# A change to a kernel

A Trainium2 kernel in Tile. Each change is traced through the code before it is run; then its result is given, and at the end why.

## The inputs

The reference program's inputs, by name, type and shape:

~~~text
x: float32 [4, 96, 64, 64]
L0_conv_ln_g: float32 [2, 96]
L0_conv_ln_b: float32 [2, 96]
L0_conv_in_w: float32 [2, 96, 384]
L0_conv_conv_w: float32 [2, 192, 4]
L0_conv_conv_b: float32 [2, 192]
L0_conv_xproj_w: float32 [2, 192, 38]
L0_conv_dt_w: float32 [2, 6, 192]
L0_conv_dt_b: float32 [2, 192]
L0_conv_A_log: float32 [2, 192, 16]
L0_conv_Dp: float32 [2, 192]
L0_conv_out_w: float32 [2, 192, 96]
L0_conv_gp_w: float32 [96, 96]
L0_conv_gp_b: float32 [96]
L0_conv_fus_w: float32 [96, 192]
L0_conv_fus_b: float32 [96]
L0_conv_bn_g: float32 [96]
L0_conv_bn_b: float32 [96]
L1_conv_norm_w: float32 [96]
L1_conv_in_proj_w: float32 [643, 96]
L1_conv_conv_w: float32 [448, 4]
L1_conv_conv_b: float32 [448]
L1_conv_dt_bias: float32 [3]
L1_conv_A_log: float32 [3]
L1_conv_D: float32 [3]
L1_conv_gnorm_w: float32 [192]
L1_conv_out_proj_w: float32 [96, 192]
L2_conv_ln_g: float32 [2, 96]
L2_conv_ln_b: float32 [2, 96]
L2_conv_in_w: float32 [2, 96, 384]
L2_conv_conv_w: float32 [2, 192, 4]
L2_conv_conv_b: float32 [2, 192]
L2_conv_xproj_w: float32 [2, 192, 38]
L2_conv_dt_w: float32 [2, 6, 192]
L2_conv_dt_b: float32 [2, 192]
L2_conv_A_log: float32 [2, 192, 16]
L2_conv_Dp: float32 [2, 192]
L2_conv_out_w: float32 [2, 192, 96]
L2_conv_gp_w: float32 [96, 96]
L2_conv_gp_b: float32 [96]
L2_conv_fus_w: float32 [96, 192]
L2_conv_fus_b: float32 [96]
L2_conv_bn_g: float32 [96]
L2_conv_bn_b: float32 [96]
L3_conv_conv_w: float32 [96, 1, 7, 7]
L3_conv_conv_b: float32 [96]
L3_conv_ln_g: float32 [96]
L3_conv_ln_b: float32 [96]
L3_conv_w1: float32 [96, 384]
L3_conv_b1: float32 [384]
L3_conv_w2: float32 [384, 96]
L3_conv_b2: float32 [96]
L3_conv_layer_scale: float32 [96, 1, 1]
~~~

## The kernel

This version passes the check below. Parts that the changes do not touch are left out, as marked.

~~~python
from contextlib import ExitStack
import numpy as np
import concourse.bass as bass
import concourse.tile as tile
from concourse import mybir
from concourse.bass import ds
from concourse.masks import make_identity
from concourse._compat import with_exitstack
F32 = mybir.dt.float32
AF = mybir.ActivationFunctionType
ALU = mybir.AluOpType
AX = mybir.AxisListType
PSUM = bass.MemoryType.PSUM
DRAM = bass.MemoryType.DRAM
B, C, HH, WW = 4, 96, 64, 64
L = HH * WW
P = 128
T = 512
# ... lines 19 to 24 left out
QUART = 32
HALFP = P // 2
HALVES = (slice(0, HALFP), slice(HALFP, P))
HEIGHT = P // NST
NQU = QUART // HEIGHT
GS = 2
STEP = 2 * T
NS = L // STEP
D0 = (0, 128, 64)
DI = 192
# ... lines 35 to 38 left out
Q = 128
# ... lines 40 to 45 left out
PE_ROWS = 4
HID = 4 * C
class Consts:
    def __init__(self, tc, pool):
# ... lines 50 to 53 left out
        make_identity(nc, self.ident)
        self.center = pool.tile([C, C], F32, name="center")
        nc.vector.tensor_scalar(self.center, self.ident[:C, :C], -1.0 / C, None, ALU.add)
        self.mean = pool.tile([C, C], F32, name="mean")
        nc.vector.memset(self.mean, 1.0 / C)
        self.eps = pool.tile([P, 1], F32, name="eps")
        nc.vector.memset(self.eps, EPS)
IN_ORDER = mybir.DependencyInfo(mybir.DependencyClass.NoSync, mybir.DependencyReason.DATA)
class Tables:
    def __init__(self, tc):
        self.tc, self.scalar = tc, tc.nc.scalar
        self.loaded = self.scalar.preload_act_table_set(EXP_LN)
        self.last = self.loaded
    def _behind(self, ins, first):
        order = mybir.DependencyInfo(mybir.DependencyClass.NoSync, mybir.DependencyReason.DATA)
        self.tc.add_manual_dep(ins.ins, first.ins.name, order, reason="table set")
    def exp_ln(self, out, in_, func, **kw):
        self.last = self.scalar.activation(out, in_, func, **kw)
        self._behind(self.last, self.loaded)
    def other(self, out, in_, func, back=True, **kw):
        ins = self.scalar.activation(out, in_, func, **kw)
        self._behind(ins, self.loaded)
        self._behind(ins, self.last)
        self.last = ins
        if not back:
            self.loaded = ins
            return
        self.loaded = self.scalar.preload_act_table_set(EXP_LN)
        self._behind(self.loaded, ins)
def rsqrt(act, out, in_, eps):
    act.exp_ln(out, in_, AF.Ln, bias=eps)
    act.exp_ln(out, out, AF.Exp, scale=-0.5)
def layernorm(nc, k, pools, src, dst, g, b, tag="ln"):
    work, psum = pools
    pc = psum.tile([P, T], F32, tag=tag, name="pc")[:C]
    nc.tensor.matmul(pc, lhsT=k.center, rhs=src, start=True, stop=True)
    sq = work.tile([C, T], F32, name="sq")
    nc.scalar.activation(sq, pc, AF.Square)
    pv = psum.tile([P, T], F32, tag=tag, name="pv")[:C]
    nc.tensor.matmul(pv, lhsT=k.mean, rhs=sq, start=True, stop=True)
    rs = work.tile([C, T], F32, name="rs")
# ... lines 95 to 107 stand in the diff
    if c == 0:
        nc.vector.memset(h[:C, 0:3], 0.0)
    else:
        nc.scalar.copy(h[:C, 0:3], h[:C, STEP : STEP + 3])
    def bank(name):
        return psum.tile([P, T], F32, tag="mm", name=name)
    centered, roots = [], []
    for n in range(2):
# ... lines 116 to 122 stand in the diff
        centered.append((pc, sq))
        yield
# ... lines 125 to 131 stand in the diff
    into = [h[:C, ds(3 + n * T, T)] for n in range(2)]
    for n in range(2):
        nc.vector.tensor_tensor(into[n], centered[n][0], roots[n], ALU.mult)
    yield
    for n in range(2):
        nc.scalar.activation(
            into[n], into[n], AF.Identity, bias=wt["ln"][:, 1:2], scale=wt["ln"][:, 0:1]
        )
    yield
    x = made["x"] = work.tile([P, 3, T], F32, name="x", bufs=2)
    for j in range(3):
        pu = bank("pu")
        for tap in range(4):
            kk = C + 1 if tap == 3 else C
            for i in range(2):
                nc.tensor.matmul(
                    pu[HALFP * i : HALFP * (i + 1)],
                    lhsT=wt["conv"][:kk, tap, D0[j] : D0[j] + HALFP],
                    rhs=h[:kk, ds(i * T + tap, T)], start=(tap == 0), stop=(tap == 3),
                )
            if tap == 3:
                nc.scalar.copy(x[:, j], pu)
                if j == 2:
                    k.act.other(x, x, AF.Silu)
            yield
    z = made["z"] = work.tile([P, 3, T], F32, name="z", bufs=2)
    def gate(j):
        pz = bank("pz")
        for i in range(2):
            nc.tensor.matmul(
                pz[HALFP * i : HALFP * (i + 1)],
                lhsT=wt["in"][:, DIN + D0[j] : DIN + D0[j] + HALFP],
                rhs=h[:C, ds(3 + i * T, T)], start=True, stop=True,
            )
        nc.scalar.copy(z[:, j], pz)
    gate(0)
    yield
    dbl = work.tile([P, T], F32, name="dbl")
    pd = bank("pd")
    for j in range(3):
        for i in range(2):
            half = ds(HALFP * i, HALFP)
            nc.tensor.matmul(
                pd[half], lhsT=wt["xproj"][half, j], rhs=x[half, j], start=(j == 0), stop=(j == 2),
            )
        if j == 2:
            nc.scalar.activation(dbl, pd, AF.Identity, bias=wt["one"])
        yield
    rows = dram.tile([P, T], F32, name="rows")
    nc.sync.dma_start(rows, dbl)
    gate(1)
# ... lines 183 to 243 stand in the diff
    store(2)
# ... lines 245 to 265 stand in the diff
        self.fuse, self.spread_out, self.reload = fuse
        self.work, self.state, self.psum = pools
        nc = tc.nc
# ... lines 269 to 275 stand in the diff
                self.tc.nc.sync.dma_start(g[name][:, i], src)
    def b_or_c(self, g, which):
        return g["made"]["bc"][:, which]
    def spread(self, g):
        nc = self.tc.nc
        g["bs"] = self.psum.tile([P, GS, T], F32, tag="bs", name="bs", bufs=2)
        if g["dma"]:
            self.exps(g, g["bs"])
            g["terms"] = g["bs"], g["du"]
            return
        for i in range(GS):
            rows = ds(HALFP * i, HALFP)
            nc.tensor.matmul(
                g["bs"][:, i], lhsT=self.sel["du"][rows, g["half"], g["q"]],
                rhs=g["made"]["du"][rows, g["j"]], start=True, stop=True,
            )
        g["terms"] = g["da"], g["bs"]
    def product(self, g):
        if g["dma"]:
            self.tc.nc.gpsimd.tensor_tensor(g["du"], g["du"], self.b_or_c(g, 0), ALU.mult)
    def exps(self, g, out):
        n = g["n"]
        self.k.act.exp_ln(out, g["da"], AF.Exp, scale=g["wt"]["a"][:, g["j"], n : n + 1])
    def decay(self, g):
        if not g["dma"]:
            self.exps(g, g["da"])
    def scan(self, g):
        nc = self.tc.nc
        c, j = g["c"], g["j"]
        da, dbx = g["terms"]
        if not g["dma"]:
            nc.vector.tensor_tensor(dbx, dbx, self.b_or_c(g, 0), ALU.mult)
        hs = self.state.tile([P, GS, T], F32, name="hs", bufs=4)
        n = g["n"]
        init = 0.0 if c == 0 else self.carry[:, j, n : n + 1]
        out, da, dbx = (x.rearrange("p i t -> p (i t)") for x in (hs, da, dbx))
        nc.vector.tensor_tensor_scan(out, da, dbx, init, ALU.mult, ALU.add)
        g["hs"] = hs
    def after(self, g):
        nc, hs = self.tc.nc, g["hs"]
        g["hc"] = self.state.tile([P, GS, T], F32, name="hc", bufs=5)
        nc.gpsimd.tensor_tensor(g["hc"], hs, self.b_or_c(g, 1), ALU.mult)
# ... lines 318 to 320 left out
    def sums(self, g, other):
        nc = self.tc.nc
        q, j, made = g["q"], g["j"], g["made"]
        if q == 0:
            made["py"] = self.psum.tile([P, T], F32, tag="py", name="py", bufs=1)
        py = made["py"]
        for x in (other, g):
            for i in range(GS):
                nc.tensor.matmul(
                    py[ds(HALFP * i + QUART * x["half"], QUART)], lhsT=self.sel["sum"][:, q],
                    rhs=x["hc"][:, i], start=(q == 0), stop=(q == NQU - 1),
                )
    def skip(self, g):
        made, j = g["made"], g["j"]
        self.tc.nc.tensor.matmul(
            made["py"], lhsT=g["wt"]["d"][:, j], rhs=made["x"][:, j], start=False, stop=False
        )
    def close(self, g):
        j, made = g["j"], g["made"]
        if j == 0:
            made["y"] = self.work.tile([P, 3, T], F32, name="y", bufs=2)
        self.tc.nc.vector.tensor_tensor(made["y"][:, j], made["py"], made["z"][:, j], ALU.mult)
    def project(self, g, i, *parts):
        nc = self.tc.nc
        half = ds(HALFP * i, HALFP)
        for j in parts:
            if j is None:
                self.po = self.psum.tile([P, T], F32, tag="po", name="po", bufs=1)[:C]
                lhsT, rhs = g["wt"]["of_x"], self.tokens(g, i)
            else:
                lhsT, rhs = g["wt"]["out"][half, j], g["made"]["y"][half, j]
            nc.tensor.matmul(self.po, lhsT=lhsT, rhs=rhs, start=(j is None), stop=(j == 2))
    def keep(self, g, i):
        xs = self.tokens(g, i)
        if g["sub"] == 0:
            self.tc.nc.scalar.copy(xs, self.po)
        else:
            self.fuse(g, i, xs, self.po)
    def run(self, steps, wts, front, first, later):
        units = [(j, q, p) for j in range(3) for q in range(NQU) for p in range(2)]
        made = [first] + [{} for _ in steps[1:]]
# ... lines 362 to 368 stand in the diff
        total, each = len(groups), len(units)
        fronts = []
        traced = self.tc.nc.cur_bb.bb.instructions
        last = {}
        for n in range(-LEAD, total + 26):
            start = len(traced)
            if (n + LEAD) % each == 0 and (step := (n + LEAD) // each + 1) < len(steps):
                fronts.append((n, front(step, made[step])))
            def at(lag):
                return groups[n - lag] if 0 <= n - lag < total else None
            for stage, lag in (
                (self.load, -5), (self.spread, -1), (self.decay, -2), (self.after, 1),
                (self.product, -2),
            ):
                if g := at(lag):
                    stage(g)
            if g := at(0):
                self.scan(g)
            if (g := at(4)) and g["last"]:
                self.close(g)
            def completed(*stages):
                for lag, what, i, subs, *rest in stages:
                    if (g := at(lag)) and g["last"] and g["j"] == 2 and g["sub"] in subs:
                        what(g, i, *rest)
            completed(
                (22, self.keep, 1, (0, 1)), (23, self.spread_out, 1, (1,)), (24, self.reload, 1, (1,)),
                (15, self.keep, 0, (0, 1)), (16, self.spread_out, 0, (1,)),
            )
            for began, parts in fronts:
                for _ in range(PACE.get(n - began, 0)):
                    next(parts, None)
            if later and n >= later[0][0]:
                if next(later[0][1], True):
                    later.pop(0)
            for lag, j in SKIP:
                if (g := at(lag)) and g["last"] and g["j"] == j:
                    self.skip(g)
            if (g := at(3)) and g["half"]:
                self.sums(g, at(4))
            completed(
# ... lines 409 to 412 left out
            for ins in traced[start:]:
                if ins.engine not in self.engines:
                    continue
                if ins.engine in last:
                    self.tc.add_manual_dep(ins, last[ins.engine].name, IN_ORDER, reason="order")
                last[ins.engine] = ins
def mamba_weights(nc, act, ident, wpool, w, sub, wt):
    def load(name, shape):
        wt[name] = wpool.tile(shape, F32, name=f"w_{name}{sub}")
# ... lines 422 to 428 left out
    nc.vector.tensor_tensor(
        conv[:C], conv[:C], wt["in"][:, None, :DIN].to_broadcast([C, 4, DIN]), ALU.mult
# ... lines 431 to 434 left out
    for half in HALVES:
        nc.sync.dma_start(xp[half, :, :nb], w["xproj"][sub, :HALFP, :, :nb])
        nc.sync.dma_start(xp[half, :, QUART : QUART + NST], w["xproj"][sub, :HALFP, :, nb:])
    wt["dt"] = wpool.tile([P, DIN], F32, name=f"w_dt{sub}")
    nc.vector.memset(wt["dt"], 0.0)
    for b in range(2):
        nc.sync.dma_start(wt["dt"][HALFP * b : HALFP * b + RANK + 1], w["dt"][sub])
    yield
    d = wpool.tile([P, 3, 1], F32, name=f"w_d{sub}")
    for half in HALVES:
        nc.sync.dma_start(d[half, :, 0], w["d"][sub, :HALFP])
    yield
    wt["d"] = wpool.tile([P, 3, P], F32, name=f"w_dd{sub}")
    nc.vector.tensor_tensor(
        wt["d"], ident[:, None].to_broadcast([P, 3, P]), d.to_broadcast([P, 3, P]), ALU.mult
    )
    wt["a"] = wpool.tile([P, 3, HALFP // HEIGHT], F32, name=f"w_a{sub}")
    for s in range(NST):
        nc.sync.dma_start(
            wt["a"][s * HEIGHT : (s + 1) * HEIGHT],
            w["a"][sub, :HALFP, :, s].rearrange("(n d) j -> d j n", d=HEIGHT),
# ... lines 456 to 459 left out
    for half in HALVES:
        nc.sync.dma_start(wt["out"][half], w["out"][sub, :HALFP])
    yield
    act.exp_ln(wt["a"], wt["a"], AF.Exp)
# ... lines 464 to 466 left out
def mamba_fusion(ctx: ExitStack, tc, k, src, dst, w):
    nc = tc.nc
    one = ctx.enter_context(tc.tile_pool(name="m1", bufs=1))
    chunks = []
    def fetch(parts=1):
# ... lines 472 to 474 left out
        chunks.append(one.tile([C, STEP], F32, name="X", bufs=5))
        for i in range(parts):
            t = ds(i * STEP // parts, STEP // parts)
            nc.sync.dma_start(
                chunks[n][:, t], src[n // NS, :, ds(n % NS * STEP + i * STEP // parts, STEP // parts)]
            )
    fetch(2)
    work = ctx.enter_context(tc.tile_pool(name="mwork", bufs=1))
    state = ctx.enter_context(tc.tile_pool(name="mstate", bufs=3))
    psum = ctx.enter_context(tc.tile_pool(name="mps", bufs=2, space=PSUM))
    dram = ctx.enter_context(tc.tile_pool(name="mdram", bufs=3, space=DRAM))
    one7 = one.tile([P, 1], F32, name="one7")
    nc.gpsimd.memset(one7, 0.0)
    for q in range(0, P // QUART, 2):
        nc.gpsimd.affine_select(
            out=one7, in_=one7, compare_op=ALU.not_equal, fill=1.0, base=-(QUART * q + RANK),
            pattern=[[0, 1]], channel_multiplier=1,
        )
    h = one.tile([C + 1, STEP + 3], F32, name="h")
    nc.vector.memset(h[C : C + 1], 1.0)
    sel = {
        "du": one.tile([P, 2, NQU, P], F32, name="seldu"),
        "sum": one.tile([P, NQU, QUART], F32, name="selsum"),
    }
    nc.gpsimd.memset(sel["du"], 0.0)
    for b in range(2):
        nc.gpsimd.affine_select(
            out=sel["du"], in_=sel["du"], compare_op=ALU.not_equal, fill=1.0, base=-HALFP * b,
            pattern=[[-QUART, 2], [-HEIGHT, NQU], [0, NST], [-1, HEIGHT]], channel_multiplier=1,
        )
    for q in range(NQU):
        pq = psum.tile([P, T], F32, tag="mm", name="pq")[:, :QUART]
        nc.tensor.transpose(pq, sel["du"][:QUART, 0, q], k.ident[:QUART, :QUART])
        nc.vector.tensor_copy(sel["sum"][:, q], pq)
    sums, means, squares = (one.tile([C, B * NT], F32, name=n) for n in ("sums", "means", "sqs"))
    def fuse(g, i, xs, po):
        n = g["b"] * NT + 2 * g["c"] + i
        b = g["b"]
        nc.scalar.activation(
            xs, po, AF.Identity, bias=gb[:, b : b + 1], accum_out=sums[:, n : n + 1]
        )
    def tokens(g, i):
        return chunks[g["b"] * NS + g["c"]][:, ds(i * T, T)]
    def spread_out(g, i):
# ... lines 519 to 525 stand in the diff
        nc.sync.dma_start(dst[g["b"], :, ds(g["c"] * STEP + i * T, T)], xs)
    def reload(g, i):
        fetch()
    fus = one.tile([C, 2, C], F32, name="fus")
    vec = one.tile([C, 4], F32, name="vec")
    wts = [{"one": one7, "of_x": k.ident[:C, :C]}, {"one": one7}]
    for _ in mamba_weights(nc, k.act, k.ident, one, w, 0, wts[0]):
        pass
    carry = one.tile([P, 3, HALFP // HEIGHT], F32, name="carry")
    steps = [(b, sub, c) for b in range(B) for sub in range(2) for c in range(NS)]
    parts = one.tile([C, B, NT], F32, name="parts")
    def front(n, made):
        b, sub, c = steps[n]
        pooled = None if sub else parts[:, b]
        return mamba_front(
            tc, k, chunks[b * NS + c], (work, psum, dram), wts[sub], pooled, c, h, made
        )
    for _ in range(4):
        fetch()
    gsum = one.tile([C, B], F32, name="gsum")
    gp = one.tile([C, B], F32, name="gp")
    gb = one.tile([C, B], F32, name="gb")
    gpw = one.tile([C, C], F32, name="gpw")
    made = {}
    for _ in front(0, made):
        pass
    def other_weights():
        yield from mamba_weights(nc, k.act, k.ident, one, w, 1, wts[1])
        nc.sync.dma_start(gpw, w["gp_wT"])
        nc.sync.dma_start(fus, w["fus_wT"].rearrange("(q c) o -> c q o", q=2))
        nc.sync.dma_start(vec, w["vecs"])
        yield
    def folded():
        wts[1]["of_x"] = fus[:, 0]
# ... lines 560 to 566 stand in the diff
            nc.scalar.copy(wts[1]["out"][:, j], pw)
            yield
    def pooled_rows(b):
        at = slice(b, b + 1)
        nc.vector.reduce_sum(gsum[:, at], parts[:, b], axis=AX.X)
        yield
        pg = psum.tile([P, T], F32, tag="po", name="pg", bufs=1)[:C, :1]
        nc.tensor.matmul(pg, lhsT=gpw, rhs=gsum[:, at], start=True, stop=True)
        nc.scalar.activation(gp[:, at], pg, AF.Relu, bias=vec[:, 0:1], scale=1.0 / L)
        yield
        pg = psum.tile([P, T], F32, tag="po", name="pg", bufs=1)[:C, :1]
        nc.tensor.matmul(pg, lhsT=fus[:, 1], rhs=gp[:, at], start=True, stop=True)
        nc.scalar.activation(gb[:, at], pg, AF.Identity, bias=vec[:, 1:2])
    each = 3 * HALFP // HEIGHT
    later = [(each, other_weights()), (2 * each - 2, folded())] + [
        ((2 * b * NS + NS) * each - 2, pooled_rows(b)) for b in range(B)
    ]
    Scan(tc, k, tokens, (work, state, psum), sel, carry, (fuse, spread_out, reload)).run(
        steps, wts, front, made, later
    )
    norm = k.norms.pop()
    n = 1.0 / (B * NT)
    mv = one.tile([C, 3], F32, name="mv")
    mean, var, between = (mv[:, i : i + 1] for i in range(3))
    nc.vector.reduce_sum(mean, sums, axis=AX.X)
    nc.vector.tensor_scalar_mul(mean, mean, n / T)
    nc.vector.tensor_scalar_add(means, means, mean)
    nc.vector.tensor_tensor(means, means, means, ALU.mult)
    nc.vector.reduce_sum(between, means, axis=AX.X)
    nc.vector.reduce_sum(var, squares, axis=AX.X)
    nc.vector.scalar_tensor_tensor(var, between, float(T), var, ALU.mult, ALU.add)
    sc, sh = norm[:, 0:1], norm[:, 1:2]
    k.act.exp_ln(sc, var, AF.Ln, scale=n / T, bias=k.eps[:C])
    k.act.exp_ln(sc, sc, AF.Exp, scale=-0.5)
    nc.vector.tensor_tensor(sc, sc, vec[:, 2:3], ALU.mult)
    nc.vector.tensor_tensor(sh, mean, sc, ALU.mult)
    nc.vector.tensor_tensor(sh, vec[:, 3:4], sh, ALU.subtract)
    return sc, sh
PIECES = (
    (0, 0, 96, 0, 0), (0, 96, 128, 1, 0), (1, 0, 64, 1, 32), (1, 64, 128, 2, 0), (2, 0, 32, 2, 64),
    (2, 32, 128, 3, 0),
# ... lines 608 to 610 left out
class Ssd:
    def __init__(self, ctx, tc, k, src, dst, w):
# ... lines 613 to 615 left out
        one = self.one = ctx.enter_context(tc.tile_pool(name="s1", bufs=1))
        self.work = ctx.enter_context(tc.tile_pool(name="swork", bufs=2))
# ... lines 618 to 632 left out
        nc.vector.tensor_scalar(
            self.mask[:, :, 0], self.tri, 1.0, 1e30, ALU.subtract, ALU.mult
# ... lines 635 to 647 left out
    def weights_of(self, w):
# ... lines 649 to 656 left out
        nc.vector.tensor_tensor(conv, conv, xs[:, None].to_broadcast([C, 4, DI]), ALU.mult)
# ... lines 658 to 673 left out
        k.act.exp_ln(self.a[:, 0], self.ad[:, 0], AF.Exp)
# ... lines 675 to 681 left out
        for j, rows, n, of in (
            (0, slice(0, P), slice(0, P), 0), (1, low, low, 1), (2, up, low, 0), (3, low, up, 0),
            (3, up, up, 2),
        ):
            nc.sync.dma_start(self.opw[rows, j], w["out"][n, of])
            nc.sync.dma_start(gn[rows, j : j + 1], w["gnorm"][n, of : of + 1])
        for j in range(4):
            nc.vector.tensor_scalar(
                self.opw[:, j], self.opw[:, j], gn[:, j : j + 1], 0.25, ALU.mult, ALU.mult
            )
    def bank(self, tag):
        bufs = {"front": 3, "out": 1}.get(tag, 2)
        return self.psum.tile([P, T], F32, tag=tag, name=tag, bufs=bufs)
    def begin(self):
        nc, k = self.nc, self.k
        rest = self.xn[1][:C]
        for c in range(NT):
            nc.sync.dma_start(self.X[:, ds(c * T, T)], self.raw[0, :, ds(c * T, T)])
            nc.sync.dma_start(rest[:, ds(PAD + c * T, T)], self.res[0, :, ds(c * T, T)])
            if c == 1:
                yield
        self.batch = 0
        rows = self.dram.tile([NH, L], F32, name="dtrows")
        sq, pd = {}, {}
        for n in range(NT + 4):
            if 0 <= (c := n - 4):
                row = self.work.tile([C, T], F32, tag="nsq", name="dtrow")[:NH]
                nc.scalar.copy(row, pd.pop(c))
                nc.scalar.dma_start(rows[:, ds(c * T, T)], row)
            if n < NT:
                x = self.X[:, ds(n * T, T)]
                nc.scalar.activation(x, x, AF.Identity, bias=self.bn[1], scale=self.bn[0])
                nc.vector.tensor_tensor(x, x, rest[:, ds(PAD + n * T, T)], ALU.add)
                sq[n] = self.work.tile([C, T], F32, tag=("nx", "nr")[n % 2], name="sq")
                nc.scalar.activation(sq[n], x, AF.Square)
            if 0 <= (c := n - 1) < NT:
                pv = self.bank("front")[:C]
                nc.tensor.matmul(pv, lhsT=k.mean, rhs=sq[c], start=True, stop=True)
                rsqrt(k.act, sq[c], pv, self.eps)
            if 0 <= (c := n - 2) < NT:
                xn = self.xn[0][:C, ds(PAD + c * T, T)]
                nc.vector.scalar_tensor_tensor(
                    xn, self.X[:, ds(c * T, T)], self.norm, sq.pop(c), ALU.mult, ALU.mult
                )
            if 0 <= (c := n - 3) < NT:
                pd[c] = self.step_rows(0, c)
        return rows
    def rmsnorm(self, b):
# ... lines 730 to 736 left out
        def affine(n, g):
            x = g["x"]
            nc.scalar.activation(x, x, AF.Identity, bias=self.bn[1], scale=self.bn[0])
        def residual(n, g):
            nc.vector.tensor_tensor(g["x"], g["x"], g["res"], ALU.add)
        def squared(n, g):
            g["sq"] = self.work.tile([C, T], F32, name="nsq")
            nc.scalar.activation(g["sq"], g["x"], AF.Square)
            nc.scalar.dma_start(self.src[b, :, ds(n * T, T)], g["x"])
        def mean(n, g):
            g["pv"] = self.bank("front")[:C]
            nc.tensor.matmul(g["pv"], lhsT=k.mean, rhs=g["sq"], start=True, stop=True)
        def root(n, g):
            rsqrt(k.act, g["sq"], g["pv"], self.eps)
        def scaled(n, g):
            xn = self.xn[0][:C, ds(PAD + n * T, T)]
            nc.vector.scalar_tensor_tensor(xn, g["x"], self.norm, g["sq"], ALU.mult, ALU.mult)
# ... lines 754 to 785 left out
    def step_rows(self, o, c):
        pd = self.bank("front")[:NH]
# ... lines 788 to 792 left out
    def step_sizes(self, rows):
        nc, k = self.nc, self.k
        n = NQ * NH
        x, ua, lg = (
            self.work.tile([n, Q], F32, tag=m, name=m, bufs=1) for m in ("dtx", "ua", "row")
# ... lines 798 to 801 left out
        nc.scalar.activation(ua, x, AF.Abs)
        lo = self.work.tile([C, T], F32, tag="nsq", name="lo")[:n, :Q]
        k.act.exp_ln(ua, ua, AF.Exp, scale=-1.0)
        k.act.exp_ln(lg, ua, AF.Ln, bias=1.0)
        nc.scalar.activation(lo, ua, AF.Identity, bias=1.0)
        yield
        nc.vector.tensor_scalar_max(x, x, 0.0)
        nc.vector.scalar_tensor_tensor(lo, lo, 1.0, ua, ALU.subtract, ALU.subtract, reverse1=True)
        yield
        nc.gpsimd.tensor_tensor(x, x, lg, ALU.add)
        nc.gpsimd.tensor_tensor(x, x, lo, ALU.add)
        yield
        yield
        pt = self.bank("front")[:, :n]
        nc.tensor.transpose(pt, x, k.ident[:n, :n])
        yield
        self.dt = self.work.tile([P, n], F32, name="dt")
        nc.vector.tensor_copy(self.dt, pt)
        yield
    def decays(self, r):
        nc, k, dt = self.nc, self.k, self.dt
        n = NQ * NH
        da, dac, dec, edac, wt, ndac, whole = (
            self.work.tile([P, n], F32, name=m)
            for m in ("da", "dac", "dec", "edac", "wt", "ndac", "whole")
        )
        coef = self.work.tile([P, NQ, 3, NH], F32, name="coef")
        nc.vector.tensor_tensor(
            da.rearrange("p (c h) -> p c h", h=NH), dt.rearrange("p (c h) -> p c h", h=NH),
            self.a.to_broadcast([P, NQ, NH]), ALU.mult,
        )
        yield
        ps = self.bank("front")
        nc.tensor.matmul(ps[:, :n], lhsT=self.tri[:, r], rhs=da, start=True, stop=True)
        nc.tensor.matmul(ps[:, n : 2 * n], lhsT=self.ones, rhs=da, start=True, stop=True)
# ... lines 837 to 840 left out
        k.act.exp_ln(dec, whole, AF.Exp)
        k.act.exp_ln(edac, dac, AF.Exp)
        nc.gpsimd.tensor_tensor(wt, whole, dac, ALU.subtract)
        pt = self.bank("front")[:n, :Q]
        nc.tensor.transpose(pt, dac, k.ident)
        yield
        row = self.work.tile([n, Q], F32, name="row", bufs=1)
        nc.vector.tensor_copy(row, pt)
        k.act.exp_ln(wt, wt, AF.Exp)
# ... lines 850 to 856 left out
        nc.vector.tensor_tensor(coef[:, :, 1], by_chunk[1], by_chunk[0], ALU.mult)
        nc.vector.tensor_copy(coef[:, :, 2], self.ad[:, 1:2].to_broadcast([P, NQ, NH]))
        return dict(ndac=ndac, dec=dec, edac=edac, coef=coef, rows=rows)
    def prelude(self, b, o, r):
        if r == 0:
            if (b, o) == (0, 0):
                rows = yield from self.begin()
                yield
            else:
                rows = yield from self.rmsnorm(b) if o == 0 else self.turn()
            self.ready.add((b, o))
            yield from self.step_sizes(rows)
        self.seq[b, o, r] = yield from self.decays(r)
# ... lines 870 to 877 left out
    def front(self, b, o, r, blk, made, following):
# ... lines 879 to 882 left out
        def at(age, what, *args):
            plan.setdefault(age, []).append((what, args))
        held = {}
# ... lines 886 to 889 left out
        def channels(c):
            p = held["x", c] = self.bank("front")[:, :DI]
# ... lines 892 to 896 left out
        def biased(c):
            nc.vector.tensor_tensor(made["x"][:, c], held.pop(("x", c)), self.xbias, ALU.add)
        def project(i):
            q, (t0, n) = i // 3, STRETCHES[i % 3]
            p = self.bank("front")
# ... lines 902 to 907 left out
        def begin(i):
            if i == 0:
                made["bc"] = self.work.tile([P, 2, BLK], F32, name="bc")
            q, t0, n, shifts = held["bc", i]
            out = made["bc"][:, q, ds(t0, n)]
            held["bc", i] = q, out, shifts
            nc.scalar.activation(
                out, shifts[3], AF.Identity, bias=self.bcbias[:, q : q + 1],
                scale=self.taps[:, q, 3:4],
            )
        def convolve(i):
            q, out, shifts = held.pop(("bc", i))
            for tap in range(3):
                nc.vector.scalar_tensor_tensor(
                    out, shifts[tap], self.taps[:, q, tap : tap + 1], out, ALU.mult, ALU.add
                )
        def gates(c):
            if c == 0:
                self.z[blk] = self.work.tile([P, QB, DI], F32, name="z", bufs=L // BLK + 1)
            p = held["z", c] = self.bank("front")[:, : 2 * DI]
# ... lines 928 to 936 left out
        def silu():
            k.act.other(made["x"], made["x"], AF.Silu, back=False)
            k.act.other(made["bc"], made["bc"], AF.Silu, back=(r == 1))
            if r == 0:
                z = self.z[blk]
                k.act.other(z, z, AF.Silu)
# ... lines 943 to 946 left out
        def turned(c):
            if c == 0:
                made["bt"] = self.work.tile([P, QB, DST], F32, name="bt")
            p = held["bt", c] = self.bank("front")
# ... lines 951 to 954 left out
        def kept(c):
# ... lines 956 to 962 left out
        for i in range(6):
            at(8 + 3 * i, project, i)
            at(9 + 3 * i, begin, i)
# ... lines 966 to 971 left out
        for c in (0, 4):
            at(33 + c // 2, turned, c)
            at(34 + c // 2, kept, c)
# ... lines 975 to 985 left out
    def mask_of(self, g):
        seg = g["seg"] = self.work.tile([P, NH, Q], F32, name="seg", bufs=6)
        self.nc.gpsimd.tensor_tensor(
            seg, g["pair"]["dr"][:, ds(g["c"] % 2 * NH, NH)],
            self.mask[:, g["r"]].to_broadcast([P, NH, Q]), ALU.add,
        )
    def decay(self, g):
        seg, n0 = g["seg"], (g["blk"] * QB + g["c"]) * NH
        ndac = self.seq_of(g)["ndac"]
        for h in range(NH):
            self.k.act.exp_ln(seg[:, h], seg[:, h], AF.Exp, bias=ndac[:, n0 + h : n0 + h + 1])
    def scores(self, g, halves):
        c, made = g["c"], g["made"]
# ... lines 999 to 1001 left out
    def weights(self, g):
        seg = g["seg"]
        self.nc.vector.tensor_tensor(
            seg, seg, g["cb"][:, None].to_broadcast([P, NH, Q]), ALU.mult
        )
    def inputs(self, g):
        c, made = g["c"], g["made"]
# ... lines 1009 to 1011 left out
        self.nc.gpsimd.tensor_tensor(
            xs, x.to_broadcast([P, 3, NH, HD]), coef.to_broadcast([P, 3, NH, HD]), ALU.mult
# ... lines 1014 to 1021 left out
    def state(self, g, halves):
        if g["last"]:
# ... lines 1024 to 1028 left out
    def decayed(self, g, before):
        if g["last"]:
            return
        g["prev"] = self.work.tile([P, DI], F32, name="prev", bufs=3)
        if not g["first"]:
            self.nc.gpsimd.tensor_tensor(
                self.heads(g["prev"]), self.heads(before["prev"]), self.by_head(g, "dec"), ALU.mult
            )
    def update(self, g):
        if g["last"]:
# ... lines 1039 to 1041 left out
        else:
            self.nc.vector.tensor_tensor(g["prev"], g["prev"], g["st"], ALU.add)
    def carried(self, g, before):
        g["py"] = self.bank("y")
# ... lines 1046 to 1056 left out
    def decayed_out(self, g):
        g["y"] = self.work.tile([P, DI], F32, name="y", bufs=3)
        if not g["first"]:
            self.nc.vector.tensor_tensor(
                self.heads(g["y"]), self.heads(g["py"][:, DI : 2 * DI]), self.by_head(g, "edac"),
                ALU.mult,
            )
    def skip(self, g):
        if not g["first"]:
            self.nc.gpsimd.tensor_tensor(g["y"], g["y"], g["xs"][:, 2], ALU.add)
    def gate(self, g):
        nc, pair, c = self.nc, g["pair"], g["c"]
        if "yz" not in pair:
            pair["yz"] = self.work.tile([P, 2, DI], F32, name="yz", bufs=3)
            pair["ssq"] = self.work.tile([P, 2], F32, name="ssq", bufs=3)
        py = g["py"][:, :DI]
        nc.vector.tensor_tensor(py, g["xs"][:, 2] if g["first"] else g["y"], py, ALU.add)
        nc.vector.tensor_tensor(pair["yz"][:, c % 2], py, g["made"]["z"][:, c], ALU.mult)
# ... lines 1075 to 1077 left out
    def scale(self, g):
        nc, k = self.nc, self.k
        yz, ssq = g["pair"]["yz"], g["pair"]["ssq"]
        k.act.exp_ln(ssq, ssq, AF.Ln, scale=1.0 / DI, bias=k.eps)
        k.act.exp_ln(ssq, ssq, AF.Exp, scale=-0.5)
        for n in range(2):
            nc.scalar.activation(yz[:, n], yz[:, n], AF.Copy, scale=ssq[:, n : n + 1])
    def by_channels(self, g):
        yz = g["pair"]["yz"]
        pt = g["pair"]["pt"] = self.bank("out")
        for n in range(3):
            tok = yz.rearrange("p i n -> p (i n)")[:, n * P : (n + 1) * P]
            self.nc.tensor.transpose(pt[:, n * Q : (n + 1) * Q], tok, self.k.ident)
    def turned(self, g):
        yt = g["pair"]["yt"] = self.work.tile([P, 3, Q], F32, name="yt")
        self.nc.vector.tensor_copy(yt.rearrange("p i n -> p (i n)"), g["pair"]["pt"][:, : 3 * Q])
    def project(self, g):
        yt = g["pair"]["yt"]
        po = g["pair"]["po"] = self.bank("out")[:C, : 2 * Q]
# ... lines 1097 to 1102 left out
    def finish(self, g):
# ... lines 1104 to 1107 left out
        X = self.X
# ... lines 1109 to 1113 left out
        self.nc.vector.tensor_tensor(x, x, po, ALU.add)
# ... lines 1115 to 1123 left out
    def run(self):
# ... lines 1125 to 1130 left out
        made = [{} for _ in steps]
        chunks = []
        for n, (b, o, r, blk) in enumerate(steps):
            for m in range(QB):
                pair = {} if m % 2 == 0 else pair
                chunks.append(dict(
                    b=b, o=o, r=r, blk=blk, c=m if r == 0 else QB - 1 - m, made=made[n], pair=pair,
                    first=(m == 0 and n % nblk == 0), last=(m == QB - 1 and n % nblk == nblk - 1),
# ... lines 1139 to 1166 left out
        last, fronts = {}, []
        for n in range(-6, len(chunks) + 7):
# ... lines 1169 to 1174 left out
            if n % QB == QB - 2 and (m := (n + 2) // QB + 1) < len(steps):
                fronts.append((4 * n, front(m)))
# ... lines 1177 to 1190 left out
            if (g := at(5)) and g["second"]:
                self.turned(g)
            if g := at(1):
                self.gate(g)
# ... lines 1195 to 1209 left out
            halves = self.bank("halves").rearrange("p (i n) -> p i n", i=2)
            if g := at(-1):
                self.state(g, halves)
# ... lines 1213 to 1216 left out
            if (g := at(2)) and g["second"]:
                self.scale(g)
# ... lines 1219 to 1233 left out
            for ins in traced[began:]:
                if ins.engine not in engines:
                    continue
                if ins.engine in last:
                    self.tc.add_manual_dep(ins, last[ins.engine].name, IN_ORDER, reason="order")
                last[ins.engine] = ins
# ... lines 1240 to 1244 left out
def convnext(ctx: ExitStack, tc, k, src, out, w):
    raw, before, (bn_scale, bn_shift), src = src
    nc = tc.nc
    one = ctx.enter_context(tc.tile_pool(name="c1", bufs=1))
    work = ctx.enter_context(tc.tile_pool(name="cwork", bufs=2))
# ... lines 1250 to 1257 left out
    def load(n):
        b, half = units[n]
        edges = (0, 8, 16, 24, 32, 35) if half == 0 else (29, 32, 40, 48, 56, 64)
        for y0, y1 in zip(edges, edges[1:]):
            size = (y1 - y0) * WW
            t = ds(y0 * WW, size)
            x, r = (work.tile([C, T], F32, name=m, bufs=3)[:, :size] for m in ("raw", "before"))
# ... lines 1265 to 1267 left out
            nc.scalar.activation(x, x, AF.Identity, bias=bn_shift, scale=bn_scale)
            row = y0 + HALF - high * half
            (nc.gpsimd if n else nc.vector).tensor_tensor(
                images[n % 4][:, row : row + y1 - y0, HALF : HALF + WW],
                x.rearrange("c (h w) -> c h w", w=WW), r.rearrange("c (h w) -> c h w", w=WW), ALU.add,
# ... lines 1273 to 1293 left out
    nc.vector.tensor_tensor(
        diag, quad.to_broadcast(diag.shape),
        taps.rearrange("p g y x -> p (g y x)")[:, :, None].to_broadcast(diag.shape), ALU.mult,
# ... lines 1297 to 1299 left out
    size = (high + PE_ROWS - 1) * wide + QUART
    below = (strip + KS - 1 - PE_ROWS) * wide
    def stack(i):
        n, g = items[i]
        band = bands[n % 4][QUART * g : QUART * (g + 1)]
        shifted = work.tile([P, size], F32, name="shifted", bufs=4)
        strips = work.tile([P, below], F32, name="strips", bufs=4)
        for s in range(4):
            nc.sync.dma_start(shifted[QUART * s : QUART * (s + 1)], band[:, ds(s, size)])
# ... lines 1309 to 1317 left out
    wt = {}
# ... lines 1319 to 1321 left out
        wt[name] = one.tile(shape, F32, name=f"c_{name}")
        nc.sync.dma_start(wt[name], w[name])
    ln_g, ln_b, b2, scale = (wt["vecs"][:, i : i + 1] for i in range(1, 5))
    shift = one.tile([C, 1], F32, name="shift")
    nc.vector.tensor_tensor(shift, b2, scale, ALU.mult)
# ... lines 1327 to 1331 left out
    nc.vector.tensor_tensor(wt["b1"], wt["b1"], pb, ALU.add)
    nc.vector.tensor_scalar_mul(wt["w1"], wt["w1"], ln_g)
    def first_taps(i):
# ... lines 1335 to 1337 left out
        for m in range(2 * PE_ROWS):
# ... lines 1339 to 1345 left out
            if m == 2 * PE_ROWS - 1:
                nc.scalar.activation(acc, p, AF.Identity, bias=conv_b[:, g : g + 1])
                accs.append(acc)
            yield
    def other_taps(i):
        n, g = items[i]
        acc = accs[i].rearrange("p (h w) -> p h w", w=WW)
        for tap in range(PE_ROWS * KS, KS * KS):
            y, x = tap // KS - PE_ROWS, tap % KS
            nc.vector.scalar_tensor_tensor(
                acc, stacks[i][1][:, y : y + strip, x : x + WW], kern[:, g, tap : tap + 1], acc,
                ALU.mult, ALU.add,
# ... lines 1358 to 1360 left out
        if g == 0:
            turned.append(work.tile([C, 4, T], F32, name="turned"))
        for s in range(4):
            nc.sync.dma_start(
                turned[n][QUART * g : QUART * (g + 1), s], accs[i][QUART * s : QUART * (s + 1)]
            )
    def bank(tag, bufs):
        return psum.tile([P, T], F32, tag=tag, name=tag, bufs=bufs)
    def center(n, s):
        pc = bank("ln", 2)[:C]
        nc.tensor.matmul(pc, lhsT=k.center, rhs=turned[n][:, s], start=True, stop=True)
        sq = work.tile([C, T], F32, name="sq")
        nc.scalar.activation(sq, pc, AF.Square)
        return pc, sq
    def variance(sq):
        pv = bank("ln", 2)[:C]
        nc.tensor.matmul(pv, lhsT=k.mean, rhs=sq, start=True, stop=True)
        rs = work.tile([C, T], F32, name="rs")
        rsqrt(k.act, rs, pv, k.eps[:C])
        return rs
    def normed(pc, rs):
        hn = work.tile([C, T], F32, name="hn")
        nc.vector.tensor_tensor(hn, pc, rs, ALU.mult)
        return hn
    def mlp(n):
        b, half = units[n]
        stored = []
        pc, sq = center(n, 0)
        yield
        rs = variance(sq)
        yield
        hn = normed(pc, rs)
        pc, sq = center(n, 1)
        yield
        rs = variance(sq)
        for s in range(4):
            for last, at in stored:
                nc.sync.dma_start(out[b, :, at], last)
            t, x = ds((4 * half + s) * T, T), hn
            g = work.tile([P, HID // P, T], F32, name="g")
            for j in range(HID // P):
                p = bank("hid", 3)
# ... lines 1403 to 1405 left out
                k.act.other(
                    g[:, j], p, AF.Gelu, bias=wt["b1"][:, j : j + 1], back=(j == HID // P - 1)
                )
                if j == 0 and s < 3:
                    hn = normed(pc, rs)
                if j == 2 and s < 2:
                    pc, sq = center(n, s + 2)
                yield
            po = bank("out", 1)[:C]
            for j in range(HID // P):
# ... lines 1416 to 1418 left out
                if j == 0 and s < 2:
                    rs = variance(sq)
                if j == HID // P - 1:
                    y = work.tile([C, T], F32, name="y", bufs=3)
                    nc.scalar.activation(y, po, AF.Identity, bias=shift, scale=scale)
                    rows = y.rearrange("c (h w) -> c h w", w=WW)
                    at = HALF + s * strip
                    nc.gpsimd.tensor_tensor(
                        rows, rows, images[n % 4][:, at : at + strip, HALF : HALF + WW], ALU.add
# ... lines 1428 to 1430 left out
        for last, at in stored:
            nc.sync.dma_start(out[b, :, at], last)
    accs, turned = [], []
# ... lines 1434 to 1436 left out
    rest = iter(())
    for i, (n, g) in enumerate(items):
        if g == 0:
            following = load(n + 2) if n + 2 < len(units) else iter(())
        if i + groups < len(items):
            stacks.append(stack(i + groups))
        ahead = first_taps(i + 2) if i + 2 < len(items) else iter(())
        here = other_taps(i)
        for m in range(2 * PE_ROWS):
            next(ahead, None)
            next(here, None)
            if m == 2 and g == 0:
                for _ in rest:
                    pass
                rest = mlp(n - 1) if n else iter(())
            next(rest, None)
# ... lines 1453 to 1457 left out
        next(rest, None)
    for last in (rest, mlp(len(units) - 1)):
        for _ in last:
# ... lines 1461 to 1473 left out
def _pack(x):
# ... lines 1475 to 1498 left out
    last = np.concatenate([np.zeros(DI, g["conv_b"].dtype), g["conv_b"], g["dt_bias"]])
    def halves(a):
        gap = np.zeros_like(a[128:])
        rest = [np.concatenate([a[128:], gap]), np.concatenate([gap, a[128:]])]
        return np.stack([a[:128]] + rest, axis=1)
    out.update(
        L1_in=np.concatenate([g["in_proj_w"].T, last[None]]),
# ... lines 1506 to 1522 left out
def kernel(**inputs):
    import concourse.bacc as bacc
    from concourse.bass_utils import run_bass_kernel_spmd
# ... lines 1526 to 1536 left out
~~~

## The check

Each version is built for the chip and then run in the instruction-level simulator with its race detector on. The run must end, and the outputs must be finite and agree with the reference within bounds. A version can fail by a data race, a semaphore race, a deadlock, NaN or inf, wrong values, a read of memory that it has not written, or a refusal by the build. The simulator fills memory that was never written with NaN and refuses most reads of bytes that still belong to an earlier tile. Tile gives a tile its slot at its first write; tiles of one tag take their slots in the order in which the code first writes them, while other ready work may be reordered; a deadlock over slots is found when the kernel is built.

## Change 1, to the kernel above

~~~diff
--- before.py
+++ after.py
@@ -95,13 +95,6 @@
     rsqrt(k.act, rs, pv, k.eps[:C])
     nc.vector.tensor_tensor(dst, pc, rs, ALU.mult)
     nc.gpsimd.tensor_scalar(dst, dst, g, b, ALU.mult, ALU.add)
-def softplus_tail(nc, act, relu, u, t, w):
-    act.exp_ln(u, u, AF.Exp, scale=-1.0)
-    act.exp_ln(t, u, AF.Ln, bias=1.0)
-    nc.scalar.activation(w, u, AF.Identity, bias=1.0)
-    nc.vector.scalar_tensor_tensor(w, w, 1.0, u, ALU.subtract, ALU.subtract, reverse1=True)
-    nc.gpsimd.tensor_tensor(relu, relu, t, ALU.add)
-    nc.gpsimd.tensor_tensor(relu, relu, w, ALU.add)
 def mamba_front(tc, k, x_in, pools, wt, parts, c, h, made):
     nc = tc.nc
     work, psum, dram = pools
@@ -116,7 +109,7 @@
         xs = x_in[:, ds(n * T, T)]
         pc = bank("pc")[:C]
         nc.tensor.matmul(pc, lhsT=k.center, rhs=xs, start=True, stop=True)
-        sq = work.tile([P, T], F32, tag="ua", name="sq", bufs=4)[:C]
+        sq = work.tile([P, T], F32, tag="ua", name="sq", bufs=3)[:C]
         if parts is not None:
             nc.scalar.activation(sq, xs, AF.Copy, accum_out=parts[:, 2 * c + n : 2 * c + n + 1])
         nc.scalar.activation(sq, pc, AF.Square)
@@ -125,7 +118,7 @@
     for n in range(2):
         pv = psum.tile([P, T], F32, tag="po", name="pv", bufs=1)[:C]
         nc.tensor.matmul(pv, lhsT=k.mean, rhs=centered[n][1], start=True, stop=True)
-        rs = work.tile([P, T], F32, tag="lg", name="rs", bufs=3)[:C]
+        rs = work.tile([P, T], F32, name="rs", bufs=2)[:C]
         rsqrt(k.act, rs, pv, k.eps[:C])
         roots.append(rs)
         yield
@@ -183,61 +176,42 @@
     yield
     bc = made["bc"] = work.tile([P, 2, 2, T], F32, name="bc", bufs=2)
     du = made["du"] = work.tile([P, 3, T], F32, name="du", bufs=2)
-    kept = []
-    def begin(j):
-        pt = bank("pt")
-        for i in range(2):
-            half = ds(HALFP * i, HALFP)
-            nc.tensor.matmul(
-                pt[half], lhsT=wt["dt"][half, D0[j] : D0[j] + HALFP], rhs=dbl[half], start=True,
-                stop=True,
-            )
-        kept.append(softplus(nc, k.act, work, pt))
-    def rest(j):
-        delta, t, u, v, x = kept[j]
-        nc.vector.scalar_tensor_tensor(delta, x, 0.0, t, ALU.max, ALU.add)
-    def lost(j):
-        u, v = kept[j][2:4]
-        nc.gpsimd.tensor_tensor(v, u, v, ALU.subtract)
-    def size(j):
-        delta, v = kept[j][0], kept[j][3]
-        nc.gpsimd.tensor_tensor(delta, delta, v, ALU.add)
+    def sizes():
+        deltas = []
+        for j in range(3):
+            pt = bank("pt")
+            for i in range(2):
+                half = ds(HALFP * i, HALFP)
+                nc.tensor.matmul(
+                    pt[half], lhsT=wt["dt"][half, D0[j] : D0[j] + HALFP], rhs=dbl[half], start=True,
+                    stop=True,
+                )
+            delta = work.tile([P, T], F32, name="delta", bufs=3)
+            k.act.other(delta, pt, AF.Softplus, back=(j == 2))
+            deltas.append(delta)
+        return deltas
     def sized(j):
-        nc.gpsimd.tensor_tensor(du[:, j], kept[j][0], made["x"][:, j], ALU.mult)
+        nc.gpsimd.tensor_tensor(du[:, j], deltas[j], x[:, j], ALU.mult)
     def store(j):
-        for name, value in (("dd", kept[j][0]), ("dg", du[:, j])):
+        for name, value in (("dd", deltas[j]), ("dg", du[:, j])):
             made[name, j] = dram.tile([P, T], F32, name=f"{name}{j}")
             nc.sync.dma_start(made[name, j], value)
-    begin(0)
+    deltas = sizes()
     yield
-    begin(1)
-    yield
-    rest(0)
-    lost(0)
     for i in range(2):
         for q in range(2):
             r = HALFP * i + (QUART if q else RANK + 1)
             nc.sync.dma_start(
                 bc[:, q, i], rows[r : r + NST, None].to_broadcast([NST, HEIGHT, T])
             )
+    sized(0)
     yield
-    size(0)
-    rest(1)
-    begin(2)
-    yield
-    sized(0)
-    lost(1)
-    rest(2)
+    store(0)
     gate(2)
     yield
-    store(0)
-    size(1)
-    yield
     sized(1)
-    lost(2)
     yield
     store(1)
-    size(2)
     yield
     sized(2)
     yield
@@ -245,21 +219,11 @@
     yield
     k.act.other(z, z, AF.Silu)
 PACE = {
-    0: 2, 1: 1, 2: 1, 3: 1, 4: 1, 6: 1, 7: 2, 8: 2, 9: 1, 10: 1, 11: 2, 12: 2, 13: 1, 15: 1, 16: 2,
-    17: 1, 18: 1, 19: 1, 20: 1, 21: 1, 22: 1, 23: 1, 24: 1, 25: 1, 26: 1, 27: 1, 28: 1, 29: 1,
+    0: 2, 1: 1, 2: 1, 3: 1, 4: 1, 6: 1, 7: 1, 8: 2, 9: 1, 10: 1, 11: 1, 12: 2, 13: 1, 14: 1, 15: 1,
+    16: 1, 17: 2, 18: 1, 19: 1, 21: 1, 22: 1, 23: 1, 25: 1, 26: 1, 27: 1, 28: 1, 29: 1,
 }
 LEAD = 8
 SKIP = ((-1, 0), (0, 1), (-2, 2))
-def softplus(nc, act, work, x):
-    u = work.tile([P, T], F32, tag="ua", name="ua", bufs=4)
-    t = work.tile([P, T], F32, tag="lg", name="lg", bufs=3)
-    nc.scalar.activation(u, x, AF.Abs)
-    act.exp_ln(u, u, AF.Exp, scale=-1.0)
-    act.exp_ln(t, u, AF.Ln, bias=1.0)
-    v = work.tile([P, T], F32, name="v", bufs=2)
-    nc.scalar.activation(v, u, AF.Identity, bias=1.0)
-    nc.scalar.activation(v, v, AF.Identity, bias=-1.0)
-    return work.tile([P, T], F32, name="delta", bufs=3), t, u, v, x
 class Scan:
     def __init__(self, tc, k, tokens, pools, sel, carry, fuse):
         self.tc, self.k, self.tokens, self.sel, self.carry = tc, k, tokens, sel, carry
@@ -269,7 +233,7 @@
         self.engines = [e.engine for e in (nc.tensor, nc.vector, nc.scalar, nc.gpsimd, nc.sync)]
     def load(self, g):
         for name, which in (("da", "dd"), ("du", "dg")) if g["dma"] else (("da", "dd"),):
-            g[name] = self.state.tile([P, GS, T], F32, tag="da", name=name, bufs=8)
+            g[name] = self.state.tile([P, GS, T], F32, tag="da", name=name, bufs=9)
             for i in range(GS):
                 r = HALFP * i + HEIGHT * g["n"]
                 src = g["made"][which, g["j"]][r : r + HEIGHT].partition_broadcast(NST)
@@ -362,7 +326,7 @@
         groups = [
             dict(
                 b=b, sub=sub, c=c, wt=wts[sub], made=made[n], j=j, q=q, half=p, n=NQU * p + q,
-                last=(q == NQU - 1 and p == 1), dma=(q % 2 == 0 and p == 1),
+                last=(q == NQU - 1 and p == 1), dma=(p == 1 and (q % 2 == 0 or (j, q) == (0, 3))),
             )
             for n, (b, sub, c) in enumerate(steps) for j, q, p in units
         ]
@@ -519,7 +483,7 @@
         n = g["b"] * NT + 2 * g["c"] + i
         xs = tokens(g, i)
         nc.scalar.mul(means[:, n : n + 1], sums[:, n : n + 1], -1.0 / T)
-        sq = work.tile([P, T], F32, tag="ua", name="sqs", bufs=4)[:C]
+        sq = work.tile([P, T], F32, tag="ua", name="sqs", bufs=3)[:C]
         nc.scalar.activation(
             sq, xs, AF.Square, bias=means[:, n : n + 1], accum_out=squares[:, n : n + 1]
         )
@@ -560,7 +524,7 @@
         for j in range(3):
             pt = psum.tile([P, T], F32, tag="po", name="pt", bufs=1)[:C, :P]
             nc.tensor.transpose(pt, wts[1]["out"][:, j], k.ident)
-            turned = work.tile([P, T], F32, tag="ua", name="turned", bufs=4)[:C, :P]
+            turned = work.tile([P, T], F32, tag="ua", name="turned", bufs=3)[:C, :P]
             nc.scalar.copy(turned, pt)
             pw = psum.tile([P, T], F32, tag="po", name="pw", bufs=1)[:, :C]
             nc.tensor.matmul(pw, lhsT=turned, rhs=fus[:, 0], start=True, stop=True)
~~~

### Trace

1. The diff, hunk by hunk.
- Hunk 1 removes `softplus_tail`, a helper.
- Hunk 2: `sq`, tag "ua", bufs 4 to 3.
- Hunk 3: `rs` leaves tag "lg" (bufs 3) for its own tag "rs" (bufs 2).
- Hunk 4: `begin/rest/lost/size` give way to `sizes()`, which holds three "mm" banks `pt`, three `delta` tiles (bufs 3) and `AF.Softplus` through `k.act.other`. `sized` and `store` read `deltas`, and the yields are regrouped.
- Hunk 5: new `PACE`; `softplus` is removed, and with it tags "lg" and "v" and the `ua` tile.
- Hunk 6: tag "da" in `state`, bufs 8 to 9.
- Hunk 7: `dma` also holds for p = 1, (j, q) = (0, 3).
- Hunks 8, 9: `sqs` and `turned`, tag "ua", bufs 3.

2. Does `PACE` still run the generator to its end? A generator with Y yields needs Y + 1 calls of `next`. Before `gate(1)`: 2 (centring) + 2 (roots) + 1 + 1 + 12 (conv, 3 × 4) + 1 (`gate(0)`) + 3 (xproj) = 22 yields.
Old tail: one after `gate(1)`; one each after `begin(0)`, `begin(1)`, the bc loads, `begin(2)`, `gate(2)`, `size(1)`, `lost(2)`, `size(2)`, `sized(2)`, `store(2)`. That is 11, so 33 yields and 34 calls. Old `PACE` has 28 entries, six of them 2: 34. The count agrees with the passing constant.
New tail: after `gate(1)`, `sizes()`, `sized(0)`, `gate(2)`, `sized(1)`, `store(1)`, `sized(2)`, `store(2)` = 8, so 30 yields and 31 calls. New `PACE` has keys 0-4 (5), 6-19 (14), 21-23 (3), 25-29 (5) = 27 entries, with 2 at keys 0, 8, 12, 17: 31. The closing `Silu` on `z` is reached at age 29.

3. Mapping calls to ages. Running totals: age 0: 2, 1: 3, 2: 4, 3: 5, 4: 6, 6: 7, 7: 8, 8: 10, 9: 11, 10: 12, 11: 13, 12: 15, 13: 16, 14: 17, 15: 18, 16: 19, 17: 21, 18: 22, 19: 23, 21: 24, 22: 25, 23: 26, 25: 27, 26: 28, 27: 29, 28: 30, 29: 31.
So `rows` and `gate(1)` fall at age 19, `sizes()` at 21, bc loads and `sized(0)` at 22, `store(0)` and `gate(2)` at 23, `store(1)` at 26, `store(2)` at 28.

4. Are the products traced before their readers? `NST` is left out. `(j, q) == (0, 3)` and `each` fit NQU = 4, HEIGHT = 8, each = 24. The front of step s begins at n = 24(s − 1) − 8, so the first group of s, index 24s, scans at age 32.
- `load` (lag −5) of unit 0 runs at age 27 and needs `("dd", 0)`, stored at 23.
- Unit 8 (j = 1) loads at age 35, after 26; unit 16 loads at 43, after 28.
- `product` (lag −2) first reads `bc` at age 31, after 22.
- `spread` reads `du[:, 0]` at age 31, after 22.
Step 0 is drained whole by `for _ in front(0, made)`. Every name exists before its first read.

5. Double-buffered tiles. `bc` (bufs 2) of step s is first written at age 22, that is n = 24s − 10; the slot belonged to step s − 2, last read by `after` at n = 24(s − 1). `du` is the same, last read by `spread` earlier still. `z` is first written at age 16, n = 24s − 16; the last `close` of step s − 2 is at 24(s − 1) − 1 + 4 = 24s − 21. All releases are traced earlier, so the in-order chain holds no cycle here.

6. Tag "mm", two slots. `sizes()` takes `pt` for j = 0, 1, 2; the third waits for the first, whose only reader is the j = 0 `Softplus`, traced before the j = 2 matmuls. `pd` was read at age 18 and the `pz` of `gate(1)` at 19. Each `pt[half]` has `start=True, stop=True` on partitions 0-63 or 64-127, so the two writes touch disjoint quadrants and all 128 × 512 elements are written before the read.

7. Tag "ua", three slots. Both `sq` are written at age 0 and read by the `pv` matmuls at ages 1 and 2. `sqs` is written in one instruction and has no reader; `turned` is read by the matmul on the next lines. At most 2 + 1 are live, which three slots hold. `rs`: two tiles written at ages 1 and 2, both read at age 3 by `tensor_tensor(into[n], ...)`; bufs 2 is exact.

8. `delta`, three slots, all written at age 21. The last reader of the previous step's `deltas[2]` is `store(2)` at its age 28, which is age 4 of this front. `deltas` is bound by `deltas = sizes()` before `sized(0)` is called.

9. Tag "da", nine slots. dma groups are now units 1, 5, 7, 9, 13, 17, 21. At trip n the loads of group n + 5 are traced before `scan` of group n, so groups n to n + 5 are live. Windows: units 0-5 hold 6 + 2 = 8; 1-6 hold 8; 2-7 hold 8; 4-9 and 5-10 hold 6 + 3 = 9; 7-12 hold 8; 21 to the next unit 2 hold 8. The maximum is 9 and `bufs=9` meets it. For unit 7, `("dg", 0)` exists from age 23, and `r = HALFP * i + 8 * 7` gives rows 56-63 and 120-127, in range. Space: +4 KiB ("da"), −2 ("ua"), −6 ("lg"), −4 ("v"), +4 ("rs") = −4 KiB per partition.

10. The `Softplus` instruction: PSUM fp32 in, SBUF fp32 out, legal for ScalarE. In `other`, `back=False` for j = 0, 1 chains each behind the last, and j = 2 reloads `EXP_LN`; the three run consecutively, so no `exp_ln` sits among them. Is the function itself available? The Trainium skill, "ScalarE: Activation LUTs", lists the functions with an ellipsis and does not name `Softplus` among them or among the set anchors. It warns that a function absent from the active set gives wrong results without a fault, unless a table load is placed first. Whether `AF.Softplus` has a table set, the Trainium skill does not say. The passing kernel builds softplus by hand in two places, `softplus` and `step_sizes`, from Abs, Exp and Ln with a correction term for the lost low bits.

11. Accuracy. The correction (`v`, `lost`, `size`) shows that small `delta` values matter to the bound. It is dropped, and `delta` feeds both `Exp` of `a · delta` and `du` across a 4096-step scan. A table fit replaces it, with an error budget that no printed line gives.

12. Weighing. Call counts, trace order, slots and PSUM use all close on printed lines, and the tightest, nine live "da" tiles, is closed by `bufs=9`. The open risk is `k.act.other(delta, pt, AF.Softplus, ...)`: a refusal at build if no table exists, then wrong values. Neither follows from a printed line. The forecast is a pass, with modest confidence.

Verdict before the run: it passes the check (chance of passing: 52 in 100).

### Result

The version passed the check. It also gave the right result on a Trainium2 chip.

## Why change 1 passed

A near version deadlocked:

~~~text
DeadlockException: Deadlock detected!
Tile pz_726 (needed by I-727, InstMatmult from kernel.py::154) is waiting for a slot of tag 'mm' of pool 'mps' (bufs=2); all of that tag's slots are held by pc_696, pc_701.
Tile da_802 (needed by I-803, InstDMACopy from kernel.py::240) is waiting for a slot of tag 'da' (without tag= or offset=, a tile's tag is its name) of pool 'mstate' (bufs=9); all of that tag's slots are held by da_633, da_656, da_679, da_710, da_735, da_758, da_778, du_682, du_781.
If the tiles on a line above must be live at the same time, raise bufs= for their tag or give some of them another tag.
  line 1497, in kernel: with tile.TileContext(nc) as tc:
~~~

From that version to this one:

~~~diff
--- before.py
+++ after.py
@@ -190,5 +190,4 @@
             k.act.other(delta, pt, AF.Softplus, back=(j == 2))
             deltas.append(delta)
-            yield
         return deltas
     def sized(j):
@@ -198,5 +197,6 @@
             made[name, j] = dram.tile([P, T], F32, name=f"{name}{j}")
             nc.sync.dma_start(made[name, j], value)
-    deltas = yield from sizes()
+    deltas = sizes()
+    yield
     for i in range(2):
         for q in range(2):
@@ -208,9 +208,9 @@
     yield
     store(0)
+    gate(2)
     yield
     sized(1)
     yield
     store(1)
-    gate(2)
     yield
     sized(2)
@@ -221,5 +221,5 @@
 PACE = {
     0: 2, 1: 1, 2: 1, 3: 1, 4: 1, 6: 1, 7: 1, 8: 2, 9: 1, 10: 1, 11: 1, 12: 2, 13: 1, 14: 1, 15: 1,
-    16: 1, 17: 2, 18: 1, 19: 1, 20: 1, 21: 1, 22: 1, 23: 2, 24:1, 25: 1, 26: 1, 27: 1, 28: 1, 29: 1,
+    16: 1, 17: 2, 18: 1, 19: 1, 21: 1, 22: 1, 23: 1, 25: 1, 26: 1, 27: 1, 28: 1, 29: 1,
 }
 LEAD = 8
~~~

The tightest place is tag "mm", two slots shared by overlapping fronts. A front starts every 24 trips, takes both `pc` at age 0 and holds them until the multiplies into `into[n]` at age 3. Those multiplies need both `pv` matmuls, traced at ages 1 and 2. `run` advances the older front first and chains each engine's instructions in trace order.

In the near version `sizes()` yields three times and `gate(2)` follows `store(1)`. That is call 30, age 25 under its `PACE`, which is age 1 of the next front. `pz` needs a slot, both are held by `pc`, and the `pv` matmuls that lead to their release are chained behind it on TensorE. The message names this: pz_726 waits while pc_696 and pc_701 hold "mm". The da_802 wait is likely downstream, since this version passes with the same `bufs=9`.

Here `gate(2)` follows `store(0)`: call 26, age 23, one trip before the next `pc`, and its copy frees `pz` at once. The original kernel also ran `gate(2)` at age 23.

The rule comes from the message and the code: a tile cannot take a slot whose release is chained behind its own first write. Tile found the cycle while building, so no program reached a chip.

The trace in hindsight. Steps 2 and 3 carried the forecast, placing `gate(2)` at age 23, but step 6 never tested that `pz` against the next front's two `pc`, the real risk. Step 12 named "da" as tightest instead.

Step 9 is false in "5-10 hold 6 + 3 = 9": `spread` has read unit 5's `da` a trip earlier, so 8. Likewise 1-6, 7-12 and 21 to 2 "hold 8" are 7 each. The maximum of 9, at units 4-9, stands.

Step 4 inferred NQU = 4 and each = 24 with `NST` left out. The build and the chip run settle the doubts of steps 10 and 11: `AF.Softplus` is accepted and accurate enough on the check's inputs.

To carry over. When the yields or the pace table of an overlapped generator change, convert each PSUM allocation to its age modulo the step period. Check that it does not fall where the next instance holds every slot of that tag and the release is chained behind it on the same engine.
